# A change to a kernel

A Trainium2 kernel in raw Bass. Each change is traced through the code before it is run; then its result is given, and at the end why.

## The inputs

The reference program's inputs, by name, type and shape:

~~~text
x: float32 [16, 256, 256]
itok_B_0_6: int32 [16]
L0_cond_down_w: float32 [8, 256, 128]
L0_cond_down_b: float32 [8, 128]
L0_cond_up_w: float32 [8, 128, 256]
L0_cond_up_b: float32 [8, 256]
L0_cond_ln_g: float32 [8, 256]
L0_cond_ln_b: float32 [8, 256]
L0_ffn_gate_w: float32 [256, 8]
L0_ffn_gate_b: float32 [8]
L0_ffn_sh_w1: float32 [256, 1024]
L0_ffn_sh_b1: float32 [1024]
L0_ffn_sh_w2: float32 [1024, 256]
L0_ffn_sh_b2: float32 [256]
L0_ffn_ew1: float32 [8, 256, 1024]
L0_ffn_eb1: float32 [8, 1024]
L0_ffn_ew2: float32 [8, 1024, 256]
L0_ffn_eb2: float32 [8, 256]
~~~

## The kernel

This version passes the check below. Parts that the changes do not touch are left out, as marked.

~~~python
import itertools
from contextlib import ExitStack
import concourse.bass as bass
from concourse import mybir
F32 = mybir.dt.float32
F16 = mybir.dt.float16
I32 = mybir.dt.int32
U32 = mybir.dt.uint32
ALU = mybir.AluOpType
ACT = mybir.ActivationFunctionType
AX = mybir.AxisListType
B, S, D = 16, 256, 256
NE, I = 8, 1024
P = 128
NT = B * S // P
TS = 256
NX = 2 * B * S // TS - 1 + NE
REGION = B * S + TS
# ... lines 19 to 22 left out
RW = D + 4
NOWHERE = 1 << 20
KINDS = ["s"] * B + ["e"] * NX
NK = len(KINDS)
# ... lines 27 to 46 stand in the diff
def adaln_moe(nc, x, xt, ids, wpack, vecs, gnb, gate_w, gate_b, w1, w2, b1, b2, out):
    ctx = ExitStack()
    with ctx:
        def sb(name, shape, dt):
            return ctx.enter_context(nc.sbuf_tensor(name, shape, dt))
# ... lines 52 to 75 stand in the diff
        ixf = sb("ixf", [P, GT, 2], F32)
        Mq = sb("Mq", [P, 2, GT, NE], F32)
        Mh = sb("Mh", [P, 2, GT, NE], F16)
# ... lines 79 to 85 left out
        pos = sb("pos", [P, 2, NT], I32)
        ident = sb("ident", [P, P], F32)
# ... lines 88 to 94 left out
        b1t = sb("b1t", [P, NE + 1, 8], F32)
        mxs = sb("mxs", [P, NE + 3], F32)
        mxa = sb("mxa", [P, NE + 3], F32)
# ... lines 98 to 102 left out
        rs = sb("rs", [P, 2, 6, 4], F32)
        i_t = sb("i_t", [P, NX], I32)
# ... lines 105 to 138 stand in the diff
        small_max = sm[0:NE + 3, 10:11]
        def part(u):
            return sm[:, 16 + u % 2:17 + u % 2]
# ... lines 142 to 154 stand in the diff
            return acc[:, 2 * (b % OR):2 * (b % OR) + 2, :]
# ... lines 156 to 162 stand in the diff
        def bank_number(k, c):
            return (4 * k + c) % 3 if KINDS[k] == "s" else c
        def bank(k, c):
            return (*H, C)[bank_number(k, c)]
# ... lines 167 to 170 left out
        d_small, d_ids, d_pad, d_add = (sem("d_" + n) for n in ("small", "ids", "pad", "add"))
        d_x = [sem(f"d_x{i}") for i in range(OR)]
        d_out = [sem(f"d_out{i}") for i in range(OR)]
# ... lines 174 to 185 stand in the diff
        p_z, p_yp, p_xt, p_lg, p_rank = (sem("p_" + n) for n in ("z", "yp", "xt", "lg", "rank"))
        p_h, p_t, p_y = (sem("p_" + n) for n in ("h", "t", "y"))
        a_zT, a_nm, a_xlT, a_xhi = (sem("a_" + n) for n in ("zT", "nm", "xlT", "xhi"))
        a_sum, a_high, a_g, a_hh, a_ex, a_xgh = (sem("a_" + n) for n in ("sum", "high", "g", "hh", "ex", "xgh"))
# ... lines 190 to 205 stand in the diff
            eng.wait_ge(d_sc[b % LR], 64 * (b // LR + 1))
        def wait_out(eng, b):
            eng.wait_ge(d_out[b % OR], 16 * (b // OR + 1))
        def wait_evacuated(eng, k):
            if KINDS[k] == "s":
                eng.wait_ge(v_acc, k + 1)
            else:
# ... lines 213 to 223 stand in the diff
                    wait_out(sp, b - OR)
                sp.dma_start(acc2(b), x[b].rearrange("(j p) d -> p j d", p=P)).then_inc(d_x[b % OR], 16)
# ... lines 226 to 230 left out
            def load_xT(b):
                if b >= TR:
                    sp.wait_ge(p_z, b - TR + 1)
                sp.dma_start(xT[b % TR], xt[b].rearrange("p k n -> p (k n)")).then_inc(d_xT[b % TR], 16)
            def load_vec(b):
                if b >= VR:
# ... lines 237 to 287 stand in the diff
                sp.dma_start(out[b].rearrange("(j p) d -> p j d", p=P), acc2(b)).then_inc(d_out[b % OR], 16)
            def pad(row):
                sp.dma_start(xs_d[row, :].rearrange("(j p) d -> p j d", p=P), bc(padt[:, :, :], [P, 2, RW])).then_inc(d_pad, 16)
# ... lines 291 to 310 left out
            for s in range(STEPS):
                if s + 2 < B:
                    load_vec(s + 2)
                if s + 3 < B:
# ... lines 315 to 350 stand in the diff
        def gpsimd_program(pool):
            pool.memset(ident[:, :], 0.0).then_inc(q_set, 1)
# ... lines 353 to 389 left out
            def scatter(b):
                g = b // GB
                pool.wait_ge(v_pos, g + 1)
                pool.wait_ge(v_meta, 3 * (g + 1))
                pool.wait_ge(q_tok, g + 1)
                for j in range(2):
                    for q in range(2):
# ... lines 397 to 403 stand in the diff
                    affine(s - 2)
# ... lines 405 to 412 stand in the diff
                wait_params(pool, k)
                if n >= 4:
                    pool.wait_ge(v_yo, n - 3)
                for j in range(2):
                    pool.tensor_scalar(b2w[:, k % 4, j, :], b2t[:, k % 3, :], wsel[:, k % 4, 0, j:j + 1], None, ALU.mult).then_inc(q_b2w, 1)
# ... lines 418 to 439 stand in the diff
                    act.wait_ge(p_yp, b - 1)
                act.activation(zT[:, b % 2, :], Z, ACT.Relu, bias=wpk[b % AR][:, 512:513]).then_inc(a_zT, 1)
            def normalise(b):
                act.wait_ge(v_rs, b // 2 + 1)
                act.wait_ge(v_y, b + 1)
                for j in range(2):
                    y, at = yb[b % YR][:, j * D:(j + 1) * D], 2 * (b % 2) + j
# ... lines 447 to 453 left out
            def high_x(b):
                act.wait_ge(v_xs, 1)
                if b >= HR:
# ... lines 457 to 472 stand in the diff
                if KINDS[k] == "e":
# ... lines 474 to 476 left out
                for half in range(2):
                    ch = 2 * c + half
# ... lines 479 to 491 left out
            for s in range(STEPS):
# ... lines 493 to 507 left out
                if 0 <= s - 2 < B:
# ... lines 509 to 533 stand in the diff
            then_own(dve.memset(padt[:, :, :], 0.0))
            dve.memset(padt[:, :, D + 3:D + 4].bitcast(I32), NOWHERE).then_inc(v_padt, 1)
            def pow2(src, inverse, scale, tmp=TMP):
# ... lines 537 to 557 left out
            dve.tensor_copy(ones16[:, :], ones[:, :]).then_inc(v_c16, 1)
# ... lines 559 to 587 stand in the diff
                dve.wait_ge(q_xb, b + 1)
                dve.tensor_tensor(yb[b % YR], A[:, :], yb[b % YR], ALU.add).then_inc(v_y, 1)
                dve.wait_ge(v_y, b + 1)
                for j in range(2):
                    dve.bn_stats(st[:, b % 2, j, :], yb[b % YR][:, j * D:(j + 1) * D]).then_inc(v_own, 1)
                    n = next(own)
                dve.wait_ge(v_own, n)
                for j in range(2):
                    dve.bn_aggr(mv[:, b // 2 % 2, 2 * (b % 2) + j, :], st[:, b % 2, j, :]).then_inc(v_own, 1)
                    n = next(own)
                dve.wait_ge(v_own, n)
# ... lines 599 to 613 left out
            def low_x(b):
                dve.wait_ge(a_xhi, b + 1)
                if b >= HR:
                    dve.wait_ge(p_h, 4 * (b - HR + 1))
                dve.scalar_tensor_tensor(xTl[:, b % HR, :], T[:, :], XS, xTh[:, b % HR, :], ALU.mult, ALU.subtract).then_inc(v_xlo, 1)
# ... lines 619 to 632 left out
            def masks(g):
                shp = [P, GT, NE]
# ... lines 635 to 650 left out
            def positions(g):
                shp = [P, GT, NE]
# ... lines 653 to 661 left out
            def weights(g):
# ... lines 663 to 675 left out
                dve.tensor_tensor(m[:, :, 0:1], d.unsqueeze(2), s.unsqueeze(2), ALU.mult).then_inc(v_meta, 1)
# ... lines 677 to 702 stand in the diff
                if k >= 2:
                    dve.wait_ge(p_y, k - 1)
                if KINDS[k] == "e":
                    wait_params(dve, k)
                if act_splits(k, c):
                    dve.wait_ge(a_hh, hh_count(k, c))
                else:
                    dve.wait_ge(a_g, 8 * k + 2 * c + 2)
                    then_own(dve.tensor_scalar(hh[:, k % 2, dst], bank(k, c)[:, :], pr[:, 9:10], None, ALU.mult))
                dve.scalar_tensor_tensor(hl[:, k % 2, dst], bank(k, c)[:, :], pr[:, 9:10], hh[:, k % 2, dst],
                                         ALU.mult, ALU.subtract).then_inc(v_lo, 1)
            def low_tile(k):
                dve.wait_ge(a_xgh, k - FE + 1)
                dve.scalar_tensor_tensor(xgl[:, k % 2, :], TG[k % 2][:, :], XS, xgh[:, k % 2, :], ALU.mult, ALU.subtract).then_inc(v_xgl, 1)
# ... lines 717 to 731 left out
            def select(k):
                n = k - FE
                pr = prm_of(k)
# ... lines 735 to 744 left out
            for s in range(STEPS):
                k = s - LAG
                if s % 2 == 0 and 2 <= s <= B:
                    roots(s // 2 - 1)
                for g in group_due(s, 4):
# ... lines 750 to 787 stand in the diff
            pe.wait_ge(q_ident, 1)
            pe.matmul(T[0:NE + 3, 0:P], mxs[:, :], ident[:, :], start=True, stop=True).then_inc(p_mxr, 1)
            pe.wait_ge(v_mxd, 1)
# ... lines 791 to 800 stand in the diff
                if b:
# ... lines 802 to 808 left out
            def up(b):
# ... lines 810 to 817 stand in the diff
            def transpose_rows(b):
                pe.wait_ge(q_xl, b + 1)
# ... lines 820 to 840 left out
            def ranks(g):
# ... lines 842 to 847 left out
                for i in range(GT - 1):
                    pe.matmul(RANK[:, (i + 1) * NE:].rearrange("p (i e) -> p i e", e=NE), ones16[:, :],
                              bc(m[:, i:i + 1, :], [P, GT - 1 - i, NE]), start=False, stop=False)
                t = pe.matmul(RANK.rearrange("p (i e) -> p i e", e=NE), ones16[:, :], bc(Ch[:, g:g + 1, :], [P, GT, NE]), start=False, stop=True)
                if g == NG - 1:
# ... lines 853 to 870 stand in the diff
                else:
                    pe.wait_ge(v_lo, FORMER[k, c] + 1)
                for half in range(2):
# ... lines 874 to 880 stand in the diff
                n = k - FE
# ... lines 882 to 907 stand in the diff
                    gemm1(k, 0)
                if s < B:
                    down(s)
                if k >= 0:
# ... lines 912 to 917 stand in the diff
                    gemm1(k, 2)
                if 0 <= s - 3 < B:
# ... lines 920 to 939 stand in the diff
        block.scalar(scalar_program)
# ... lines 941 to 971 left out
~~~

## The check

Each version is built for the chip and then run in the instruction-level simulator with its race detector on. The run must end, and the outputs must be finite and agree with the reference within bounds. A version can fail by a data race, a semaphore race, a deadlock, NaN or inf, wrong values, a read of memory that it has not written, or a refusal by the build. The simulator fills memory that was never written with NaN and refuses most reads of bytes that still belong to an earlier tile.

## Change 1, to the kernel above

~~~diff
--- before.py
+++ after.py
@@ -27,20 +27,29 @@
 FE = B
 LAG = 6
 STEPS = B + LAG
-GB = 4
+GB = 2
 GT = 2 * GB
 NG = B // GB
-GR = 6
+GR = 4
 OR, YR, VR, AR, TR, LR, HR = 13, 5, 5, 3, 3, 8, 5
-UNITS = [(NE, 0), (NE, 1)] + [(e, m) for e in range(NE) for m in range(2)]
-NU = len(UNITS)
-UNIT_STEP = [0, 1, *range(3, NU + 1)]
+NS = 3
+PT = 2 * B * S // NE // TS
+PW = 8192
+NU = 2 + 2 * NE
+SHARED_STEP = (2, 3)
+def unit_of(p, m):
+    return 2 + 2 * p + m
+def position_at(n):
+    return min(NE - 1, n // PT)
+def expert_units(n, m, late):
+    p, rest = divmod(n + late, PT)
+    return [unit_of(p, m)] if rest == 0 and 1 <= p < NE else []
 def act_splits(k, c):
-    return KINDS[k] == "s" and c % 2 == 1
+    return c == 3 or KINDS[k] == "s" and c == 1
 def hh_count(k, c):
     return sum(act_splits(i, j) for i in range(k + 1) for j in range(4) if (i, j) <= (k, c))
-def units_at(s):
-    return [u for u in range(NU) if UNIT_STEP[u] == s]
+def shared_at(s):
+    return [u for u in range(2) if SHARED_STEP[u] == s]
 def group_due(s, late):
     g, rest = divmod(s - late - (GB - 1), GB)
     return [g] if rest == 0 and 0 <= g < NG else []
@@ -52,24 +61,23 @@
         def sem(name):
             return ctx.enter_context(nc.semaphore(name))
         xs_d = nc.dram_tensor("xs_sorted", (ROWS, RW), F32, kind="Internal").ap()
-        ws_d = nc.dram_tensor("w_split", (NE, 2, P, 2 * 2048), F16, kind="Internal").ap()
-        prm_d = nc.dram_tensor("prm", (NE, P, 16), F32, kind="Internal").ap()
         out_rows = out.rearrange("b s d -> (b s) d")
-        acc = sb("acc", [P, 2 * OR, D], F32)
-        xl = sb("xl", [P, 2 * LR, RW], F32)
-        xTh = sb("xTh", [P, HR, 2 * TS], F16)
-        xTl = sb("xTl", [P, HR, 2 * TS], F16)
-        wsh = sb("wsh", [P, 2, 2, 2048], F16)
-        we = sb("we", [P, 2, 2, 2, 2048], F16)
-        stage = sb("stage", [P, 4, 2048], F32)
+        arena = sb("arena", [P, NE * PW], F16)
+        stage = sb("stage", [P, NS, 2048], F32)
         hh = sb("hh", [P, 2, 2048], F16)
         hl = sb("hl", [P, 2, 2048], F16)
-        scr = sb("scr", [P, 10500], F32)
+        xg = sb("xg", [P, GR, 2, RW], F32)
+        xgh = sb("xgh", [P, 2, 512], F16)
+        xgl = sb("xgl", [P, 2, 512], F16)
+        yo = sb("yo", [P, 2, 2, D], F32)
+        b2t = sb("b2t", [P, 3, D], F32)
+        b2w = sb("b2w", [P, 4, 2, D], F32)
+        tok = sb("tok", [P, 4, 2], I32)
         padt = sb("padt", [P, 1, RW], F32)
         b2s = sb("b2s", [P, D], F32)
-        prm = sb("prm_t", [P, 3, 16], F32)
-        prms = sb("prms", [P, 16], F32)
-        prmw = sb("prmw", [P, 2, 16], F32)
+        prm = sb("prm_t", [P, 3, 12], F32)
+        prms = sb("prms", [P, 12], F32)
+        prmp = sb("prmp", [P, NE, 12], F32)
         Lt = sb("Lt", [P, GT, NE], F32)
         MX = sb("MX", [P, GT, 8], F32)
         ix8 = sb("ix8", [P, GT, 8], U32)
@@ -105,34 +113,46 @@
         r_iota = sb("r_iota", [P, NE], F32)
         ebase = sb("ebase", [P, NE], F32)
         r_tile = sb("r_tile", [1, 2, NX], F32)
+        key = sb("key", [P, 2, NE], F32)
+        gt = sb("gt", [P, NE, NE], F32)
+        vals = sb("vals", [P, 3, NE], F32)
+        sel = sb("sel", [P, 3, NE, NE], F32)
+        srt = sb("srt", [P, 3, NE], F32)
         ce = sb("ce", [1, 8, NE], F32)
         ci = sb("ci", [1, 2, NE], I32)
-        etab = sb("etab", [1, 2, NX], I32)
+        dl = sb("dl", [1, 3, NE], F32)
+        etab = sb("etab", [1, 4, NX], I32)
+        utab = sb("utab", [1, NE], I32)
         ptab = sb("ptab", [1, NE], I32)
         wsel = sb("wsel", [P, 4, 2, 2], F32)
-        def views(at, width, n):
-            return [scr[:, a:a + width] for a in range(at, at + n * width, width)]
-        wpk = views(0, 513, AR)
-        xT = views(1540, 512, TR)
-        yb = views(3076, 512, YR)
-        xlT = scr[:, 5636:6148]
-        vec = views(6148, 3 * D, VR)
-        zT = scr[:, 9988:10500].rearrange("p (s d) -> p s d", s=2)
-        xg = scr[:, 0:2 * GR * RW].rearrange("p (s j d) -> p s j d", s=GR, j=2)
-        xgh = scr[:, 3120:3632].bitcast(F16).rearrange("p (s n) -> p s n", s=2)
-        xgl = scr[:, 3632:4144].bitcast(F16).rearrange("p (s n) -> p s n", s=2)
-        yo = scr[:, 4144:5168].rearrange("p (s j d) -> p s j d", s=2, j=2)
-        b2t = scr[:, 5168:5936].rearrange("p (s d) -> p s d", s=3)
-        ge = scr[0:1, 3076:3076 + 2 * NX * NE].rearrange("p (a t e) -> p a t e", a=2, e=NE)
-        ef = scr[0:1, 3800:3800 + 2 * NX].rearrange("p (a t) -> p a t", a=2)
-        b2w = scr[:, 5936:7984].rearrange("p (s j d) -> p s j d", s=4, j=2)
+        spare = b2w[0:1, :, :, :].rearrange("p s j d -> p (s j d)")
+        ge = spare[:, 0:NX * NE].rearrange("p (t e) -> p t e", e=NE)
+        gd = spare[:, NX * NE:4 * NX * NE].rearrange("p (i t e) -> p i t e", i=3, e=NE)
+        ef = spare[:, 4 * NX * NE:4 * NX * NE + 3 * NX].rearrange("p (i t) -> p i t", i=3)
+        words = arena[:, :].bitcast(F32)
+        taken = itertools.accumulate((VR * 3 * D, YR * 512, 512, 512, AR * 513, TR * 512, 2 * LR * RW, HR * 256, HR * 256,
+                                      2 * OR * D, PW // 2), initial=PW // 2)
+        def views(width, n):
+            at = next(taken)
+            return [words[:, a:a + width] for a in range(at, at + n * width, width)]
+        vec = views(3 * D, VR)
+        yb = views(512, YR)
+        zT = views(512, 1)[0].rearrange("p (s d) -> p s d", s=2)
+        xlT = views(512, 1)[0]
+        wpk = views(513, AR)
+        xT = views(512, TR)
+        xl = views(2 * LR * RW, 1)[0].rearrange("p (i d) -> p i d", d=RW)
+        xTh = views(HR * 256, 1)[0].bitcast(F16).rearrange("p (i n) -> p i n", i=HR)
+        xTl = views(HR * 256, 1)[0].bitcast(F16).rearrange("p (i n) -> p i n", i=HR)
+        acc = views(2 * OR * D, 1)[0].rearrange("p (i d) -> p i d", d=D)
+        wsh = views(PW // 2, 1)[0].bitcast(F16).rearrange("p (m h n) -> p m h n", m=2, h=2)
         H = [ctx.enter_context(nc.psum_tensor(f"H{i}", [P, 512], F32)) for i in range(3)]
         Y = [ctx.enter_context(nc.psum_tensor(f"Y{i}", [P, 512], F32)) for i in range(2)]
         A = ctx.enter_context(nc.psum_tensor("A", [P, 512], F32))
         T = ctx.enter_context(nc.psum_tensor("T", [P, 512], F32))
         C = ctx.enter_context(nc.psum_tensor("C", [P, 512], F32))
         TG = (A, T)
-        Z, RANK, COUNT, BOUND, LG = C[:, 0:256], T[:, 0:64], T[:, 64:72], A[:, 0:P], C[:, 0:2 * NE]
+        Z, RANK, COUNT, LG = C[:, 0:256], T[:, 0:GT * NE], T[:, 64:72], C[:, 0:2 * NE]
         XS, XI, XM = sm[:, 0:1], sm[:, 1:2], sm[:, 2:3]
         HI_, TMP, WI, HB = sm[:, 3:4], sm[:, 4:5], sm[:, 5:6], sm[:, 6:7]
         XN, GM, TMP2 = sm[:, 7:8], sm[:, 8:9], sm[:, 9:10]
@@ -142,13 +162,21 @@
         def scale_of(u):
             return sm[:, 12 + u % 2:13 + u % 2]
         def unit_dst(u):
-            ex, m = UNITS[u]
-            if ex == NE:
-                return wsh[:, m, :, :]
-            return we[:, u % 4 // 2, u % 2, :, :]
+            if u < 2:
+                return wsh[:, u, :, :]
+            return arena[:, (u - 2) * (PW // 2):(u - 1) * (PW // 2)].rearrange("p (h n) -> p h n", h=2)
         def unit_prm(u):
-            ex, _ = UNITS[u]
-            return prms if ex == NE else prmw[:, ex % 2, :]
+            return prms if u < 2 else prmp[:, (u - 2) // 2, :]
+        def bound_of(u):
+            if u < 2:
+                return A[:, 0:P]
+            n = bound_tile(u)
+            return (T if n < 0 else TG[n % 2])[:, 0:P]
+        def bound_tile(u):
+            p, m = divmod(u - 2, 2)
+            return PT * (p - 1) + 1 + m if p else -1
+        def bounds_ahead(n):
+            return 4 + sum(bound_tile(u) <= n for u in range(4, NU))
         def prm_of(k):
             return prms if KINDS[k] == "s" else prm[:, k % 3, :]
         def acc2(b):
@@ -156,7 +184,7 @@
         def rows_of(b):
             return xl[:, 2 * (b % LR):2 * (b % LR) + 2, :]
         def meta_of(g):
-            at = GT * (g % 2)
+            at = GT * (g % (LR // GB))
             return xl[:, at:at + GT, D:RW]
         def bc(ap, shape):
             return ap.broadcast_to(shape)
@@ -174,12 +202,9 @@
         d_wp = [sem(f"d_wp{i}") for i in range(AR)]
         d_xT = [sem(f"d_xT{i}") for i in range(TR)]
         d_vec = [sem(f"d_vec{i}") for i in range(VR)]
-        d_st = [sem(f"d_st{i}") for i in range(4)]
-        d_ws = [sem(f"d_ws{i}") for i in range(4)]
-        d_pw = [sem(f"d_pw{i}") for i in range(2)]
+        d_st = [sem(f"d_st{i}") for i in range(NS)]
+        d_b1 = [sem(f"d_b1{i}") for i in range(2)]
         d_sc = [sem(f"d_sc{i}") for i in range(LR)]
-        d_w1 = [sem(f"d_w1{i}") for i in range(2)]
-        d_w2 = [sem(f"d_w2{i}") for i in range(2)]
         d_xg = [sem(f"d_xg{i}") for i in range(GR)]
         d_pr = [sem(f"d_pr{i}") for i in range(3)]
         p_mxr, p_mxb, p_sum = (sem("p_" + n) for n in ("mxr", "mxb", "sum"))
@@ -190,16 +215,14 @@
         v_own = sem("v_own")
         v_padt, v_c16, v_mxs, v_mxd, v_xs, v_y, v_rs, v_xlo, v_L = (
             sem("v_" + n) for n in ("padt", "c16", "mxs", "mxd", "xs", "y", "rs", "xlo", "L"))
-        v_scale, v_low, v_M, v_C, v_sc, v_A, v_pos, v_meta, v_ends, v_etab = (
-            sem("v_" + n) for n in ("scale", "low", "M", "C", "sc", "A", "pos", "meta", "ends", "etab"))
+        v_scale, v_low, v_M, v_C, v_sc, v_A, v_pos, v_meta, v_ends, v_utab, v_etab = (
+            sem("v_" + n) for n in ("scale", "low", "M", "C", "sc", "A", "pos", "meta", "ends", "utab", "etab"))
         v_lo, v_xgl, v_acc, v_yo, v_sel = (sem("v_" + n) for n in ("lo", "xgl", "acc", "yo", "sel"))
         q_set, q_ident, q_tri, q_iota = (sem("q_" + n) for n in ("set", "ident", "tri", "iota"))
-        q_xb, q_b2s, q_yg, q_xl, q_acc, q_tok, q_b2w = (
-            sem("q_" + n) for n in ("xb", "b2s", "yg", "xl", "acc", "tok", "b2w"))
-        def wait_stored(eng, u):
-            eng.wait_ge(d_ws[u % 4], 16 * ((u - 2) // 4 + 1))
+        q_xb, q_b2s, q_yg, q_xl, q_acc, q_tok, q_b2w, q_own = (
+            sem("q_" + n) for n in ("xb", "b2s", "yg", "xl", "acc", "tok", "b2w", "own"))
         def wait_staged(eng, u):
-            eng.wait_ge(d_st[u % 4], 16 * (u // 4 + 1))
+            eng.wait_ge(d_st[u % NS], 16 * (u // NS + 1))
         def wait_vec(eng, b):
             eng.wait_ge(d_vec[b % VR], 16 * (b // VR + 1))
         def wait_scattered(eng, b):
@@ -213,11 +236,11 @@
                 eng.wait_ge(v_yo, k - FE + 1)
         def wait_params(eng, k):
             eng.wait_ge(d_pr[k % 3], 32 * ((k - FE) // 3 + 1))
-        def stage_source(u):
-            ex, m = UNITS[u]
-            if m == 0:
-                return w1[ex].rearrange("(k p) n -> p k n", p=P), stage[:, u % 4, :].rearrange("p (k n) -> p k n", k=2)
-            return w2[ex].rearrange("(k p) n -> p k n", p=P), stage[:, u % 4, :].rearrange("p (k n) -> p k n", k=8)
+        def stage_pair(u, expert):
+            slot = stage[:, u % NS, :]
+            if u % 2 == 0:
+                return w1[expert].rearrange("a (k p) n -> p (a k) n", p=P), slot.rearrange("p (k n) -> p k n", k=2)
+            return w2[expert].rearrange("a (k p) n -> p (a k) n", p=P), slot.rearrange("p (k n) -> p k n", k=8)
         def sync_program(sp):
             def load_x(b):
                 if b >= OR:
@@ -237,51 +260,40 @@
                     sp.wait_ge(q_xl, b - VR + 1)
                 r = sp.value_load(idt[0:1, b:b + 1], min_val=0, max_val=NE - 1)
                 sp.dma_start(vec[b % VR], vecs[bass.ds(r, 1), :].broadcast_to([P, 3 * D])).then_inc(d_vec[b % VR], 16)
-            def load_stage(u):
-                if u >= 4:
-                    sp.wait_ge(v_low, u - 3)
-                src, dst = stage_source(u)
-                sp.dma_start(dst, src).then_inc(d_st[u % 4], 16)
-            def store_unit(u):
-                ex, m = UNITS[u]
-                sp.wait_ge(v_low, u + 1)
-                sp.dma_start(ws_d[ex, m, :, :], unit_dst(u).rearrange("p h n -> p (h n)")).then_inc(d_ws[u % 4], 16)
-                if m == 1:
-                    sp.wait_ge(v_scale, u + 1)
-                    sp.dma_start(prm_d[ex, :, :], prmw[:, ex % 2, :]).then_inc(d_pw[ex % 2], 16)
+            def load_shared(u):
+                src, dst = stage_pair(u, slice(NE, NE + 1))
+                sp.dma_start(dst, src).then_inc(d_st[u % NS], 16)
+            def load_unit(u):
+                p, m = divmod(u - 2, 2)
+                sp.wait_ge(v_utab, 1)
+                if u >= NS:
+                    sp.wait_ge(v_low, u - NS + 1)
+                r = sp.value_load(utab[0:1, p:p + 1], min_val=0, max_val=NE - 1)
+                src, dst = stage_pair(u, bass.ds(r, 1))
+                sp.dma_start(dst, src).then_inc(d_st[u % NS], 16)
+                if m == 0:
+                    sp.dma_start(prmp[:, p, 0:8], b1[:, bass.ds(r, 1), :].rearrange("p a n -> p (a n)")).then_inc(d_b1[p % 2], 16)
             def load_tile_x(k):
                 n = k - FE
                 sp.wait_ge(v_etab, 1)
                 sp.wait_ge(d_pad, 16 * (NE + 1))
                 if n >= GR:
-                    sp.wait_ge(d_add, 32 * (n - GR + 1))
+                    sp.wait_ge(p_t, n - GR + 1)
+                    sp.wait_ge(v_sel, n - GR + 1)
+                    sp.wait_ge(q_own, n - GR + 1)
                 for b in range(B - LR, B):
                     wait_scattered(sp, b)
-                r = sp.value_load(etab[0:1, 1, n:n + 1], min_val=0, max_val=NE * REGION)
+                r = sp.value_load(etab[0:1, 3, n:n + 1], min_val=0, max_val=NE * REGION)
                 sp.dma_start(xg[:, k % GR, :, :], xs_d[bass.ds(r, TS), :].rearrange("(j p) d -> p j d", p=P)).then_inc(d_xg[k % GR], 16)
-            def load_weights(k, m):
+            def load_params(k):
                 n = k - FE
                 sp.wait_ge(v_etab, 1)
-                if n < 2:
-                    for u in range(NU - 4, NU):
-                        wait_stored(sp, u)
-                elif m == 0:
-                    sp.wait_ge(p_h, 4 * (k - 1))
-                else:
-                    sp.wait_ge(p_y, k - 1)
-                r = sp.value_load(etab[0:1, 0, n:n + 1], min_val=0, max_val=NE - 1)
-                sp.dma_start(we[:, k % 2, m, :, :].rearrange("p h n -> p (h n)"),
-                             ws_d[bass.ds(r, 1), m, :, :].rearrange("a p n -> p (a n)")).then_inc((d_w1 if m == 0 else d_w2)[k % 2], 16)
-            def load_params(k):
-                n = k - FE
-                if n == 0:
-                    sp.wait_ge(v_etab, 1)
-                    sp.wait_ge(d_pw[0], 16 * NE // 2)
-                    sp.wait_ge(d_pw[1], 16 * NE // 2)
+                sp.wait_ge(v_scale, unit_of(position_at(n), 1) + 1)
                 if n >= 3:
                     wait_evacuated(sp, k - 3)
-                r = sp.value_load(etab[0:1, 0, n:n + 1], min_val=0, max_val=NE - 1)
-                sp.dma_start(prm[:, k % 3, :], prm_d[bass.ds(r, 1), :, :].rearrange("a p n -> p (a n)")).then_inc(d_pr[k % 3], 16)
+                p = sp.value_load(etab[0:1, 1, n:n + 1], min_val=0, max_val=NE - 1)
+                sp.dma_start(prm[:, k % 3, :], prmp[:, bass.ds(p, 1), :].rearrange("p a n -> p (a n)")).then_inc(d_pr[k % 3], 16)
+                r = sp.value_load(etab[0:1, 2, n:n + 1], min_val=0, max_val=NE - 1)
                 sp.dma_start(b2t[:, k % 3, :], b2[bass.ds(r, 1), :].broadcast_to([P, D])).then_inc(d_pr[k % 3], 16)
             def store_out(b):
                 sp.wait_ge(v_acc, b + 1)
@@ -315,36 +327,36 @@
                     load_x(s + 3)
                     load_xT(s + 3)
                 if s < 2:
-                    load_stage(s + 2)
-                for u in units_at(s - 3):
-                    if u + 4 < NU:
-                        load_stage(u + 4)
-                    if u >= 2:
-                        store_unit(u)
-                if 0 <= s - LAG - 2 < B - 4:
+                    load_shared(s)
+                if 0 <= s - LAG - 2 and s < STEPS - 3:
                     store_out(s - LAG - 2)
                 if s + 3 < B:
                     load_adapter(s + 3)
+            load_unit(2)
+            load_unit(3)
             sp.wait_ge(v_ends, 1)
             for e in range(NE):
                 r = sp.value_load(ptab[0:1, e:e + 1], min_val=0, max_val=NE * REGION - TS)
                 pad(bass.ds(r, TS))
-            for k in (FE, FE + 1):
-                load_params(k)
-                load_weights(k, 0)
-                load_weights(k, 1)
+            store_out(B - 5)
+            load_unit(4)
+            store_out(B - 4)
             for k in (FE, FE + 1):
                 load_tile_x(k)
-            for b in range(B - 4, B):
-                store_out(b)
+            load_params(FE)
+            store_out(B - 3)
+            store_out(B - 2)
+            load_unit(5)
+            store_out(B - 1)
             for k in range(FE, NK):
+                n = k - FE
+                if k + 1 < NK:
+                    load_params(k + 1)
                 if k + 2 < NK:
-                    load_weights(k + 2, 0)
                     load_tile_x(k + 2)
-                if k > FE and k + 1 < NK:
-                    load_weights(k + 1, 1)
-                if k + 2 < NK:
-                    load_params(k + 2)
+                for u in expert_units(n, 0, 6) + expert_units(n, 1, 5):
+                    if u >= 6:
+                        load_unit(u)
             for b in range(B - OR, B):
                 wait_out(sp, b)
             sp.wait_ge(d_add, 32 * NX)
@@ -397,7 +409,7 @@
                         pool.indirect_dma_start(xs_d, bass.IndirectOffsetOnAxis(pos[:, q, 2 * b + j:2 * b + j + 1], 0),
                                                 rows_of(b)[:, j, :], None).then_inc(d_sc[b % LR], 16)
             sums(0)
-            for s in range(B + 2 * GB):
+            for s in range(B + 2 * GB + 2):
                 if s + 1 < B:
                     sums(s + 1)
                 if 0 <= s - 2 < B:
@@ -405,8 +417,14 @@
                     residual(s - 2)
                 for g in group_due(s, 4):
                     tokens(g)
-                if 0 <= s - 2 * GB + 1 < B:
-                    scatter(s - 2 * GB + 1)
+                if 0 <= s - 2 * GB - 2 < B:
+                    scatter(s - 2 * GB - 2)
+            def keep_tokens(k):
+                n = k - FE
+                pool.wait_ge(d_xg[k % GR], 16 * (n // GR + 1))
+                if n >= 4:
+                    pool.wait_ge(d_add, 32 * (n - 3))
+                pool.tensor_copy(tok[:, k % 4, :].unsqueeze(2), xg[:, k % GR, :, D + 3:D + 4].bitcast(I32)).then_inc(q_own, 1)
             def weigh_bias(k):
                 n = k - FE
                 pool.wait_ge(v_sel, n + 1)
@@ -418,22 +436,22 @@
             def add_rows(k):
                 n = k - FE
                 pool.wait_ge(v_yo, n + 1)
+                pool.wait_ge(q_own, n + 1)
                 if n:
                     pool.wait_ge(d_add, 32 * n)
                 for j in range(2):
-                    pool.indirect_dma_start(out_rows, bass.IndirectOffsetOnAxis(xg[:, k % GR, j, D + 3:D + 4].bitcast(I32), 0), yo[:, k % 2, j, :],
+                    pool.indirect_dma_start(out_rows, bass.IndirectOffsetOnAxis(tok[:, k % 4, j:j + 1], 0), yo[:, k % 2, j, :],
                                             None, bounds_check=B * S - 1, oob_is_err=False, compute_op=ALU.add).then_inc(d_add, 16)
+            keep_tokens(FE)
             weigh_bias(FE)
             for b in range(B - OR, B):
                 wait_out(pool, b)
             for k in range(FE + 1, NK):
+                keep_tokens(k)
                 weigh_bias(k)
                 add_rows(k - 1)
             add_rows(NK - 1)
         def scalar_program(act):
-            for u in range(2):
-                src, dst = stage_source(u)
-                act.dma_start(dst, src).then_inc(d_st[u % 4], 16)
             def relu(b):
                 act.wait_ge(p_z, b + 1)
                 if b >= 2:
@@ -457,16 +475,24 @@
                     act.wait_ge(p_h, 4 * (b - HR + 1))
                 act.activation(xTh[:, b % HR, :], T[:, :], ACT.Copy, scale=XS).then_inc(a_xhi, 1)
             def unit_sums(u):
-                if u >= 6:
-                    wait_stored(act, u - 4)
                 wait_staged(act, u)
                 if u >= 2:
                     act.wait_ge(p_sum, u - 1)
-                act.activation(unit_dst(u)[:, 0, :], stage[:, u % 4, :], ACT.Abs, accum_out=part(u)).then_inc(a_sum, 1)
+                if u == unit_of(1, 0):
+                    act.wait_ge(q_xl, B)
+                    act.wait_ge(v_y, B)
+                if u == unit_of(2, 0):
+                    act.wait_ge(p_y, B)
+                    act.wait_ge(v_acc, B)
+                    for b in range(B - OR, B):
+                        wait_out(act, b)
+                    for b in range(B - LR, B):
+                        wait_scattered(act, b)
+                act.activation(unit_dst(u)[:, 0, :], stage[:, u % NS, :], ACT.Abs, accum_out=part(u)).then_inc(a_sum, 1)
             def unit_high(u):
                 act.wait_ge(a_sum, u + 1)
                 act.wait_ge(v_scale, u + 1)
-                act.activation(unit_dst(u)[:, 0, :], stage[:, u % 4, :], ACT.Copy, scale=scale_of(u)).then_inc(a_high, 1)
+                act.activation(unit_dst(u)[:, 0, :], stage[:, u % NS, :], ACT.Copy, scale=scale_of(u)).then_inc(a_high, 1)
             def gelu(k, c):
                 pr = prm_of(k)
                 act.wait_ge(p_h, 4 * k + c + 1)
@@ -509,25 +535,36 @@
                     normalise(s - 2)
                 if k >= 0:
                     gelu(k, 2)
-                for u in units_at(s - 2):
+                for u in shared_at(s - 2):
                     unit_high(u)
-                for u in units_at(s):
+                for u in shared_at(s):
                     unit_sums(u)
+                if s == STEPS - 2:
+                    unit_sums(unit_of(0, 0))
+                if s == STEPS - 1:
+                    unit_high(unit_of(0, 0))
                 if k >= 0:
                     gelu(k, 3)
+                if s == STEPS - 2:
+                    unit_sums(unit_of(0, 1))
             high_tile(FE)
             for k in range(FE, NK):
+                n = k - FE
                 for c in range(4):
                     gelu(k, c)
                 if k + 1 < NK:
                     high_tile(k + 1)
+                if n == 0:
+                    unit_high(unit_of(0, 1))
+                for u in expert_units(n, 0, 2) + expert_units(n, 1, 1):
+                    unit_high(u)
+                for u in expert_units(n, 0, 4) + expert_units(n, 1, 3):
+                    unit_sums(u)
         def vector_program(dve):
             own = itertools.count(1)
             def then_own(instruction):
                 instruction.then_inc(v_own, 1)
                 dve.wait_ge(v_own, next(own))
-            dve.memset(prmw[:, :, :], 0.0).then_inc(v_own, 1)
-            next(own)
             dve.memset(Ch[:, 0, :], 0.0).then_inc(v_C, 1)
             dve.memset(Cf[:, :], 0.0).then_inc(v_own, 1)
             next(own)
@@ -559,29 +596,41 @@
             dve.wait_ge(q_iota, 1)
             then_own(dve.tensor_copy(r_iota[:, :], i_t[:, 0:NE]))
             then_own(dve.tensor_scalar(ebase[:, :], r_iota[:, :], float(REGION), None, ALU.mult))
+            dve.tensor_scalar(key[:, 0, :], r_iota[:, :], -1.0, float(NE - 1), ALU.mult, ALU.add).then_inc(v_own, 1)
+            next(own)
+            dve.tensor_copy(vals[:, 0, :], r_iota[:, :]).then_inc(v_own, 1)
+            next(own)
+            dve.tensor_copy(vals[:, 1, :], mxa[:, 0:NE]).then_inc(v_own, 1)
+            next(own)
+            dve.memset(dl[:, 0, 0:NE - 1], 1.0).then_inc(v_own, 1)
+            next(own)
+            dve.memset(dl[:, 0:2, NE - 1:NE], 0.0).then_inc(v_own, 1)
+            next(own)
+            dve.memset(dl[:, 2, NE - 1:NE], 2.0 * NE * REGION).then_inc(v_own, 1)
+            next(own)
             then_own(dve.tensor_copy(r_tile[:, 0, :], i_t[0:1, :]))
             then_own(dve.tensor_scalar(r_tile[:, 1, :], r_tile[:, 0, :], float(TS), None, ALU.mult))
             def unit_scale(u):
-                ex, m = UNITS[u]
+                p, m = divmod(u - 2, 2)
                 pr = unit_prm(u)
                 dve.wait_ge(p_sum, u + 1)
-                if ex < NE and ex >= 2 and m == 0:
-                    dve.wait_ge(d_pw[ex % 2], 16 * (ex // 2))
-                then_own(dve.tensor_reduce(GM, BOUND, AX.X, ALU.max))
+                then_own(dve.tensor_reduce(GM, bound_of(u), AX.X, ALU.max))
                 then_own(pow2(GM, WI, scale_of(u)))
                 if m == 0:
-                    if ex < NE:
-                        then_own(dve.tensor_copy(pr[:, 0:8], b1t[:, ex, :]))
-                        then_own(dve.memset(pr[:, 11:12], float(ex)))
+                    bias_max = mxa[:, NE:NE + 1]
+                    if p >= 0:
+                        dve.wait_ge(d_b1[p % 2], 16 * (p // 2 + 1))
+                        then_own(dve.tensor_copy(pr[:, 11:12], srt[:, 0, p:p + 1]))
+                        bias_max = srt[:, 1, p:p + 1]
                     then_own(dve.tensor_scalar(pr[:, 8:9], WI, XI, None, ALU.mult))
-                    then_own(dve.tensor_scalar(HB, GM, XN, mxa[:, ex:ex + 1], ALU.mult, ALU.add))
+                    then_own(dve.tensor_scalar(HB, GM, XN, bias_max, ALU.mult, ALU.add))
                     pow2(HB, HI_, pr[:, 9:10], TMP2).then_inc(v_scale, 1)
                 else:
                     dve.tensor_scalar(pr[:, 10:11], WI, HI_, None, ALU.mult).then_inc(v_scale, 1)
                 dve.wait_ge(v_scale, u + 1)
             def unit_low(u):
                 dve.wait_ge(a_high, u + 1)
-                dve.scalar_tensor_tensor(unit_dst(u)[:, 1, :], stage[:, u % 4, :], scale_of(u), unit_dst(u)[:, 0, :],
+                dve.scalar_tensor_tensor(unit_dst(u)[:, 1, :], stage[:, u % NS, :], scale_of(u), unit_dst(u)[:, 0, :],
                                          ALU.mult, ALU.subtract).then_inc(v_low, 1)
             def statistics(b):
                 dve.wait_ge(p_yp, b + 1)
@@ -677,26 +726,48 @@
                 dve.tensor_tensor(m[:, :, 1:2], p2.unsqueeze(2), s.unsqueeze(2), ALU.mult).then_inc(v_meta, 1)
                 dve.tensor_copy(m[:, :, 2:3], ixf[:, :, 0:1]).then_inc(v_meta, 1)
             def tables():
-                n, top = ce[:, 0, :], ce[:, 1, :]
-                dve.tensor_copy(n, COUNT[0:1, :]).then_inc(v_own, 1)
-                dve.wait_ge(v_own, next(own))
-                dve.tensor_tensor(ptab[:, :], n, ebase[0:1, :], ALU.add).then_inc(v_ends, 1)
-                then_own(dve.tensor_scalar(ci[:, 0, :], n, float(TS - 1), None, ALU.add))
+                shp, top = [P, NE, NE], ce[:, 1, :]
+                then_own(dve.tensor_copy(vals[:, 2, :], COUNT))
+                dve.tensor_tensor(ptab[:, :], vals[0:1, 2, :], ebase[0:1, :], ALU.add).then_inc(v_ends, 1)
+                then_own(dve.scalar_tensor_tensor(key[:, 1, :], vals[:, 2, :], float(NE), key[:, 0, :], ALU.mult, ALU.add))
+                then_own(dve.tensor_tensor(gt[:, :, :], bc(key[:, 1:2, :], shp), bc(key[:, 1, :].unsqueeze(2), shp), ALU.is_gt))
+                then_own(dve.reduce_sum(key[:, 1, :], gt[:, :, :], AX.X))
+                then_own(dve.tensor_tensor(gt[:, :, :], bc(key[:, 1:2, :], shp), bc(r_iota[:, :].unsqueeze(2), shp), ALU.is_equal))
+                for i in range(3):
+                    dve.tensor_tensor(sel[:, i, :, :], gt[:, :, :], bc(vals[:, i:i + 1, :], shp), ALU.mult).then_inc(v_own, 1)
+                    n = next(own)
+                dve.wait_ge(v_own, n)
+                then_own(dve.reduce_sum(srt[:, :, :], sel[:, :, :, :], AX.X))
+                dve.tensor_copy(utab[:, :], srt[0:1, 0, :]).then_inc(v_utab, 1)
+                then_own(dve.tensor_scalar(ci[:, 0, :], srt[0:1, 2, :], float(TS - 1), None, ALU.add))
                 then_own(dve.tensor_scalar(ci[:, 1, :], ci[:, 0, :], 8, None, ALU.arith_shift_right))
                 then_own(dve.tensor_copy(top, ci[:, 1, :]))
                 for a, c, h in ((1, 2, 1), (2, 3, 2), (3, 4, 4)):
                     dve.tensor_tensor(ce[:, c, h:], ce[:, a, h:], ce[:, a, :NE - h], ALU.add).then_inc(v_own, 1)
                     next(own)
                     then_own(dve.tensor_copy(ce[:, c, :h], ce[:, a, :h]))
-                then_own(dve.tensor_scalar(ce[:, 5, :], top, -float(TS), float(REGION), ALU.mult, ALU.add))
+                then_own(dve.tensor_tensor(ce[:, 5, :], ce[:, 4, :], top, ALU.subtract))
+                then_own(dve.tensor_scalar(ce[:, 6, :], srt[0:1, 0, :], float(REGION), None, ALU.mult))
+                then_own(dve.scalar_tensor_tensor(ce[:, 7, :], ce[:, 5, :], -float(TS), ce[:, 6, :], ALU.mult, ALU.add))
+                dve.tensor_tensor(dl[:, 1, 0:NE - 1], srt[0:1, 0, 1:NE], srt[0:1, 0, 0:NE - 1], ALU.subtract).then_inc(v_own, 1)
+                next(own)
+                dve.tensor_tensor(dl[:, 2, 0:NE - 1], ce[:, 7, 1:NE], ce[:, 7, 0:NE - 1], ALU.subtract).then_inc(v_own, 1)
+                next(own)
                 shp = [1, NX, NE]
-                then_own(dve.tensor_tensor(ge[:, 0, :, :], bc(r_tile[:, 0, :].unsqueeze(2), shp), bc(ce[:, 4, :].unsqueeze(1), shp), ALU.is_ge))
-                then_own(dve.tensor_tensor(ge[:, 1, :, :], ge[:, 0, :, :], bc(ce[:, 5, :].unsqueeze(1), shp), ALU.mult))
-                then_own(dve.reduce_sum(ef[:, :, :], ge[:, :, :, :], AX.X))
-                then_own(dve.tensor_tensor(ef[:, 1, :], ef[:, 1, :], r_tile[:, 1, :], ALU.add))
-                dve.tensor_scalar(etab[:, 0, :], ef[:, 0, :], float(NE - 1), None, ALU.min).then_inc(v_own, 1)
+                then_own(dve.tensor_tensor(ge[:, :, :], bc(r_tile[:, 0, :].unsqueeze(2), shp), bc(ce[:, 4, :].unsqueeze(1), shp), ALU.is_ge))
+                for i in range(3):
+                    dve.tensor_tensor(gd[:, i, :, :], ge[:, :, :], bc(dl[:, i:i + 1, :], shp), ALU.mult).then_inc(v_own, 1)
+                    n = next(own)
+                dve.wait_ge(v_own, n)
+                then_own(dve.reduce_sum(ef[:, :, :], gd[:, :, :, :], AX.X))
+                dve.tensor_scalar(etab[:, 0, :], ef[:, 0, :], float(PW), None, ALU.mult).then_inc(v_own, 1)
                 next(own)
-                dve.tensor_scalar(etab[:, 1, :], ef[:, 1, :], float(NE * REGION), None, ALU.min).then_inc(v_etab, 1)
+                dve.tensor_copy(etab[:, 1, :], ef[:, 0, :]).then_inc(v_own, 1)
+                next(own)
+                dve.tensor_scalar(etab[:, 2, :], ef[:, 1, :], srt[0:1, 0, 0:1], None, ALU.add).then_inc(v_own, 1)
+                next(own)
+                then_own(dve.scalar_tensor_tensor(ef[:, 2, :], ef[:, 2, :], ce[:, 7, 0:1], r_tile[:, 1, :], ALU.add, ALU.add))
+                dve.tensor_scalar(etab[:, 3, :], ef[:, 2, :], float(NE * REGION), None, ALU.min).then_inc(v_etab, 1)
             def split_h(k, c):
                 pr = prm_of(k)
                 dst = slice(c * 512, (c + 1) * 512)
@@ -750,38 +821,51 @@
                     positions(g)
                 if k >= 0:
                     split_h(k, 0)
-                if s < B:
-                    statistics(s)
-                if k >= 0:
-                    split_h(k, 1)
-                if 0 <= s - 3 < B:
-                    low_x(s - 3)
                 for g in group_due(s, 4):
                     weights(g)
                     if g == NG - 1:
                         tables()
                 if k >= 0:
+                    split_h(k, 1)
+                if 0 <= s - 3 < B:
+                    low_x(s - 3)
+                if s < B:
+                    statistics(s)
+                if s == STEPS - 1:
+                    unit_low(unit_of(0, 0))
+                if k >= 0:
                     split_h(k, 2)
-                for u in units_at(s - 2):
-                    unit_low(u)
-                if k >= 0:
-                    split_h(k, 3)
                 if 0 <= s - 3 < B:
                     top_two(s - 3)
                 for g in group_due(s, 3):
                     masks(g)
-                for u in units_at(s - 1):
+                if k >= 0:
+                    split_h(k, 3)
+                for u in shared_at(s - 2):
+                    unit_low(u)
+                for u in shared_at(s - 1):
                     unit_scale(u)
+                if s == STEPS - 2:
+                    unit_scale(unit_of(0, 0))
+                if s == STEPS - 1:
+                    unit_scale(unit_of(0, 1))
+                    low_tile(FE)
                 if k >= 1:
                     evacuate(k - 1)
-            low_tile(FE)
             for k in range(FE, NK + 1):
+                n = k - FE
                 if k < NK:
                     for c in range(4):
                         split_h(k, c)
                     select(k)
                 if k + 1 < NK:
                     low_tile(k + 1)
+                if n == 0:
+                    unit_low(unit_of(0, 1))
+                for u in expert_units(n, 0, 2) + expert_units(n, 1, 1):
+                    unit_low(u)
+                for u in expert_units(n, 0, 3) + expert_units(n, 1, 2):
+                    unit_scale(u)
                 evacuate(k - 1)
         def tensor_program(pe):
             pe.wait_ge(v_mxs, 1)
@@ -791,10 +875,13 @@
             pe.matmul(T[:, 0:NE + 3], ones[0:NE + 3, :], mxd[:, :], start=True, stop=True).then_inc(p_mxb, 1)
             def unit_bound(u):
                 pe.wait_ge(a_sum, u + 1)
-                pe.wait_ge(v_y, min(UNIT_STEP[u] + 2, B))
+                if u < 2:
+                    pe.wait_ge(v_y, SHARED_STEP[u] + 2)
+                elif u < 4:
+                    pe.wait_ge(v_utab, 1)
                 if u:
                     pe.wait_ge(v_scale, u)
-                pe.matmul(BOUND, part(u).broadcast_to([P, P]), ident[:, :], start=True, stop=True).then_inc(p_sum, 1)
+                pe.matmul(bound_of(u), part(u).broadcast_to([P, P]), ident[:, :], start=True, stop=True).then_inc(p_sum, 1)
             def down(b):
                 pe.wait_ge(d_wp[b % AR], 16 * (b // AR + 1))
                 pe.wait_ge(d_xT[b % TR], 16 * (b // TR + 1))
@@ -810,8 +897,9 @@
                 pe.wait_ge(a_zT, b + 1)
                 if b:
                     pe.wait_ge(v_y, b)
-                if b >= 2:
-                    pe.wait_ge(v_scale, sum(at + 1 < b for at in UNIT_STEP))
+                ahead = sum(at + 1 < b for at in SHARED_STEP)
+                if ahead:
+                    pe.wait_ge(v_scale, ahead)
                 for j in range(2):
                     t = pe.matmul(A[:, j * D:(j + 1) * D], zT[:, b % 2, j * P:(j + 1) * P], wpk[b % AR][:, 256:512], start=True, stop=True)
                 t.then_inc(p_yp, 1)
@@ -853,18 +941,24 @@
                     pe.wait_ge(v_C, NG + 1)
                     t = pe.matmul(COUNT, ones16[:, :], Ch[:, NG, :], start=True, stop=True)
                 t.then_inc(p_rank, 1)
-            def halves(k):
+            register = {}
+            def find_weights(k):
+                n = k - FE
+                pe.wait_ge(v_etab, 1)
+                register[k] = pe.value_load(etab[0:1, 0, n:n + 1], min_val=0, max_val=(NE - 1) * PW)
+            def weights_of(k, m, h, at, width):
                 if KINDS[k] == "s":
-                    return xTh[:, k % HR, :], xTl[:, k % HR, :], [[wsh[:, m, h, :] for h in range(2)] for m in range(2)]
-                return xgh[:, k % 2, :], xgl[:, k % 2, :], [[we[:, k % 2, m, h, :] for h in range(2)] for m in range(2)]
+                    return wsh[:, m, h, at:at + width]
+                return arena[:, bass.ds(register[k] + ((2 * m + h) * 2048 + at), width)]
             def gemm1(k, c):
-                xh, xo, W = halves(k)
                 if KINDS[k] == "s":
+                    xh, xo = xTh[:, k % HR, :], xTl[:, k % HR, :]
                     pe.wait_ge(v_xlo, k + 1)
-                    pe.wait_ge(v_low, 2)
+                    pe.wait_ge(v_low, 1)
                 else:
+                    xh, xo = xgh[:, k % 2, :], xgl[:, k % 2, :]
                     pe.wait_ge(v_xgl, k - FE + 1)
-                    pe.wait_ge(d_w1[k % 2], 16 * ((k - FE) // 2 + 1))
+                    pe.wait_ge(v_low, unit_of(position_at(k - FE), 0) + 1)
                 if FORMER[k, c] is None:
                     if KINDS[k] == "e":
                         pe.wait_ge(v_L, B)
@@ -874,7 +968,7 @@
                     col = (2 * c + half) * P
                     terms = [(q, h, v) for q in range(2) for h, v in ((0, xh), (0, xo), (1, xh))]
                     for i, (q, h, v) in enumerate(terms):
-                        t = pe.matmul(bank(k, c)[:, half * 256:(half + 1) * 256], W[0][h][:, q * 1024 + col:q * 1024 + col + P],
+                        t = pe.matmul(bank(k, c)[:, half * 256:(half + 1) * 256], weights_of(k, 0, h, q * 1024 + col, P),
                                       v[:, q * 256:(q + 1) * 256], start=i == 0, stop=i == 5)
                 t.then_inc(p_h, 1)
             def turn(k):
@@ -882,26 +976,30 @@
                 pe.wait_ge(d_xg[k % GR], 16 * (n // GR + 1))
                 if n >= 2:
                     pe.wait_ge(v_xgl, n - 1)
+                    pe.wait_ge(v_scale, bounds_ahead(n - 2))
+                elif n == 1:
+                    pe.wait_ge(v_scale, 4)
                 else:
-                    pe.wait_ge(v_scale, NU)
-                    pe.wait_ge(v_etab, 1)
+                    pe.wait_ge(v_y, B)
                 for j in range(2):
                     for q in range(2):
                         t = pe.transpose(TG[k % 2][:, q * 256 + j * P:q * 256 + (j + 1) * P], xg[:, k % GR, j, q * P:(q + 1) * P], ident[:, :])
                 t.then_inc(p_t, 1)
-            def gemm2(k):
-                _, _, W = halves(k)
-                pe.wait_ge(v_lo, 4 * k + 4)
-                if k >= 2:
-                    wait_evacuated(pe, k - 2)
-                if KINDS[k] == "e":
-                    pe.wait_ge(d_w2[k % 2], 16 * ((k - FE) // 2 + 1))
-                for j in range(2):
-                    for ch in range(8):
-                        for n, (hx, h) in enumerate(((hh, 0), (hh, 1), (hl, 0))):
-                            t = pe.matmul(Y[k % 2][:, j * D:(j + 1) * D], hx[:, k % 2, ch * 256 + j * P:ch * 256 + (j + 1) * P],
-                                          W[1][h][:, ch * D:(ch + 1) * D], start=ch == 0 and n == 0, stop=ch == 7 and n == 2)
-                t.then_inc(p_y, 1)
+            def gemm2(k, j):
+                if j == 0:
+                    pe.wait_ge(v_lo, 4 * k + 4)
+                    if k >= 2:
+                        wait_evacuated(pe, k - 2)
+                    if KINDS[k] == "s":
+                        pe.wait_ge(v_low, 2)
+                    else:
+                        pe.wait_ge(v_low, unit_of(position_at(k - FE), 1) + 1)
+                for ch in range(8):
+                    for n, (hx, h) in enumerate(((hh, 0), (hh, 1), (hl, 0))):
+                        t = pe.matmul(Y[k % 2][:, j * D:(j + 1) * D], hx[:, k % 2, ch * 256 + j * P:ch * 256 + (j + 1) * P],
+                                      weights_of(k, 1, h, ch * D, D), start=ch == 0 and n == 0, stop=ch == 7 and n == 2)
+                if j == 1:
+                    t.then_inc(p_y, 1)
             for s in range(STEPS):
                 k = s - LAG
                 if k >= 0:
@@ -912,6 +1010,8 @@
                     gemm1(k, 1)
                 if 0 <= s - 3 < B:
                     transpose_rows(s - 3)
+                if s == STEPS - 1:
+                    unit_bound(unit_of(0, 1))
                 if s < B:
                     up(s)
                 if k >= 0:
@@ -920,20 +1020,30 @@
                     logits(s - 3)
                 if k >= 0:
                     gemm1(k, 3)
-                for u in units_at(s - 1):
+                for u in shared_at(s - 1):
                     unit_bound(u)
+                if s == STEPS - 2:
+                    unit_bound(unit_of(0, 0))
                 if k >= 1:
-                    gemm2(k - 1)
+                    gemm2(k - 1, 0)
                 for g in group_due(s, 3):
                     ranks(g)
-            turn(FE)
+                if s == STEPS - 1:
+                    turn(FE)
+                if k >= 1:
+                    gemm2(k - 1, 1)
             for k in range(FE, NK + 1):
+                n = k - FE
                 if k < NK:
+                    find_weights(k)
                     for c in range(4):
                         gemm1(k, c)
+                    for u in expert_units(n, 0, 3) + expert_units(n, 1, 2):
+                        unit_bound(u)
                 if k + 1 < NK:
                     turn(k + 1)
-                gemm2(k - 1)
+                gemm2(k - 1, 0)
+                gemm2(k - 1, 1)
         block = ctx.enter_context(nc.Block())
         block.sync(sync_program)
         block.gpsimd(gpsimd_program)
~~~

### Trace

1. Hunks in order.
- Constants: GB=2, GT=4, NG=8, GR=4, NS=3, PT=4, PW=8192, NU=18. NX=39, FE=16 and STEPS=22 are unchanged. `act_splits` is now true for c==3 on expert tiles.
- Buffers: `arena` [P,65536] f16 replaces acc/xl/xTh/xTl/wsh/we/scr. New tiles are xg, xgh, xgl, yo, b2t, b2w, tok and prmp.
- New key/gt/vals/sel/srt/dl/utab; ge/gd/ef live in b2w; phase-one views are cut from the arena.
- unit_dst, bound_of (A, T, TG), bounds_ahead, meta_of.
- Semaphores: d_b1, v_utab and q_own added; d_ws, d_pw, d_w1 and d_w2 removed.
- SP: load_shared, load_unit, load_params from `prmp[:, bass.ds(p, 1), :]`, new tail order.
- Pool: scatter lag, keep_tokens.
- ACT, DVE and PE: units scheduled inside the expert loop, a new tables(), register-offset weights, gemm2 split by j.

2. Arena layout in words (32768 in all; a position is 4096 words).
- Views start at 4096: vec to 7936, yb 10496, zT 11008, xlT 11520, wpk 13059, xT 14595.
- RW=260, so xl is 4160 words, to 18755. xTh 20035, xTl 21315, acc 6656 words to 27971, wsh to 32067. This fits.
- Position 0 overlays nothing.
- Unit 4 (4096–6144) and unit 5 overlay vec and the first 256 words of yb[0]. unit_sums(4) waits q_xl≥16 and v_y≥16. yb[0] was last used by b=15.
- Unit 5 is summed after the gelus of expert tile n=1. The Pool readers are covered by q_xl≥16 if affine is the last reader; those lines are left out.
- unit_sums(6) waits p_y, v_acc, the outs and the scatters before the remaining views are overwritten.

3. Unit schedule for position p.
- m=0: sums at n=4p-4, bound and scale at 4p-3, high and low at 4p-2. m=1 is one trip later.
- bound_tile(u)=4(p-1)+1+m gives 4p-3+m, which matches.
- Tile n uses position at most n//4, because counts are sorted and sum to 8192. If the actual position exceeded n//4, some of the first positions would hold fewer than 4 tiles. That can happen only for later positions, after larger earlier ones, so the cumulative count stays ≥4(p+1). The v_low waits suffice.

4. Deadlock question at the phase change.
- SP: load_unit(2) waits v_utab. load_unit(3) waits v_low≥1, and load_unit(4) waits v_low≥2; both come from the shared units at steps 4 and 5.
- tables() has g=7 due at s-4-1=14, so s=19. Its ranks come at s=18.
- SP's loop stores only for s<19, so b≤10. v_acc≥11 comes from evacuate(10) at s=17. No cycle here.
- Pool: tokens(7) at s=19, scatter(15) at s=21 with range 22. Complete.
- ACT s=20: unit_sums(2), then gelu(14,3), then unit_sums(3). These need p_sum≥1 and ≥2, both long met.
- PE s=20: unit_bound(2) comes after gemm1(14,3). DVE s=20 has unit_scale(2), then evacuate(13), which needs gemm2(13); that follows the bound on PE.
- PE s=21: unit_bound(3) needs a_sum≥4 and v_scale≥3, both from s=20. turn(FE) needs d_xg.
- SP before load_tile_x(FE): store_out(11) and store_out(12) need v_acc≥13, from evacuate(12) at s=19. The pads and scatters do not depend on later PE work.
- DVE s=21: low_tile(FE) waits a_xgh≥1 ahead of evacuate(14). ACT's high_tile(FE) follows gelu(15,3), needs turn(FE), and turn precedes gemm2(14,1). The chain resolves.
- load_params(FE) waits v_scale≥4, from s=21. store_out(15) needs evacuate(15), which follows split_h(FE) and select(FE); those need params(FE), already issued.

5. Expert loop, n=0 and n=1.
- DVE at n=0: low_tile(17), unit_low(3), evacuate(15). PE at n=0: gemm1(16), turn(17) with v_scale≥4, gemm2(15).
- load_unit(5) waits v_low≥3, given at s=21.
- ACT at n=1: unit_sums(5) needs p_sum≥4, met.
- PE at n=1: unit_bound(4) waits a_sum≥5 and v_scale≥4.
- SP at k=16: load_params(17) needs v_scale≥4. Later load_params(k+1) for n+1=4 needs v_scale≥6, from DVE at n=2.
- load_unit(6) is issued at n=2 and waits v_low≥4. load_unit(7) at n=3 waits v_low≥5, from n=2. Both are available.
- unit_sums(6) at n=4 finds its stage loaded.

6. PSUM question for the bounds.
- Bound 4 writes TG[1]=T at n=1, after gemm1(17) waited v_xgl≥2, so low_tile(17) has read T. high_tile(17) is ordered before it through a_xgh.
- turn(19) next writes T and waits bounds_ahead(1)=5, which covers scale(4).
- Bound 5 writes A at n=2, and turn(20) waits bounds_ahead(2)=6. Closed.
- Bound 2 writes T at s=20. T was read by tables (COUNT, closed by v_utab) and by low_x(15) at s=18, earlier on DVE than tables. Bound 3 waits v_scale≥3.
- turn(FE) uses TG[0]=A and waits v_y≥16.
- Shared bounds at s=3 and 4 wait v_y≥4 and ≥5, matching up(3) and up(4). up(4) waits v_scale≥1 and up(5) waits ≥2. DVE scale(0) is at s=3. Closed.

7. ge/gd/ef in b2w.
- The size is 4·312+117=1365 ≤ 2048 words.
- The first b2w write waits v_sel≥1, which DVE gives after tables.
- etab rows 0–2 increment v_own but are not each waited on their own. The then_own that follows waits the running count, which includes them. The dl writes are covered the same way.

8. The d_b1 semaphores.
- Position p+2's b1 load is issued after load_unit's wait on v_low≥u-2.
- For p=2, u=6 waits v_low≥4, which follows unit_scale(2)'s wait of 16 on DVE. No two transfers on one semaphore overlap.
- For d_st, a reload waits v_low of the slot's previous unit, so those are ordered too.

9. prmp and load_params.
- Columns 0:8 come by DMA; 8, 9 and 11 from scale m=0; 10 from m=1. All are covered by the v_scale wait.
- The source offset is a register with range 0..7. The actual position is written per step 3.
- The dynamic source may be tracked as covering all of prmp, in which case it would overlap later scale writes. The same applies to PE's register reads of `arena`. The Trainium skill does not say how the detector treats them.

10. tok and xg reuse.
- keep_tokens waits d_xg and d_add≥32(n-3), which frees tok slot k%4.
- load_tile_x waits p_t, v_sel and q_own, covering the three readers of xg.
- add_rows waits q_own for its same-engine read.
- q_own increments in Pool order, with a d_xg wait between them.

11. gemm2 split at s=21.
- The Y group j=0 completes with stop before ranks and turn, which use other banks.
- hh/hl reuse waits p_y≥k-1, which is still given after j=1.
- For c==3 on expert tiles ACT writes hh; its wait on p_y lies in left-out lines 479–491.

12. Legality and space.
- The arena is 128 KiB, stage 24, hh/hl 16, xg 8.1, xgh/xgl 4, yo 4, b2t 3, b2w 8. That is about 195 KiB, plus small tables (sel 768 B, gt 256 B, padt 1 KiB, b2s 1 KiB) against about 208. The left-out tiles prevent a full sum.
- gemm1's stationary operand now has a register-held start, and 39 PE value_loads are kept in `register`. The Trainium skill does not say whether LDWEIGHTS accepts that, or how many registers there are.
- meta_of: GT·(g%4) gives rows 0, 4, 8, 12, which match rows_of for b=2g.

13. Weighing. No printed line yields a cycle or an unordered pair on these traces. The riskiest new access is PE's register-offset read of `arena` against ACT/DVE unit writes. It is closed by `pe.wait_ge(v_low, unit_of(position_at(k - FE), 0) + 1)` and its m=1 twin. A build refusal on dynamic weights or space, and a race in unseen lines, remain possible. A pass is the forecast.

Verdict before the run: it passes the check (chance of passing: 57 in 100).

### Result

The version passed the check. It also gave the right result on a Trainium2 chip.

## Why change 1 passed

A near version read memory that it had not written, or went out of bounds:

~~~text
RuntimeError: Attempt to read data for sbuf tensor prmp (id: 21) accessed memory that's partially uninitialized
~~~

From that version to this one:

~~~diff
--- before.py
+++ after.py
@@ -76,7 +76,7 @@
         padt = sb("padt", [P, 1, RW], F32)
         b2s = sb("b2s", [P, D], F32)
-        prm = sb("prm_t", [P, 3, 16], F32)
-        prms = sb("prms", [P, 16], F32)
-        prmp = sb("prmp", [P, NE, 16], F32)
+        prm = sb("prm_t", [P, 3, 12], F32)
+        prms = sb("prms", [P, 12], F32)
+        prmp = sb("prmp", [P, NE, 12], F32)
         Lt = sb("Lt", [P, GT, NE], F32)
         MX = sb("MX", [P, GT, 8], F32)
~~~

The most fragile new access is the copy in `load_params`: `sp.dma_start(prm[:, k % 3, :], prmp[:, bass.ds(p, 1), :]...)`. It reads a whole row of `prmp`, every column, so every column must have been written. The rule comes from the check and the message: the simulator refuses such a row copy when it reads memory that was never written.

The writers are few. The `b1` DMA in `load_unit` fills `prmp[:, p, 0:8]`. `unit_scale` with m == 0 fills `pr[:, 8:9]`, `pr[:, 9:10]` and `pr[:, 11:12]`, and with m == 1 fills `pr[:, 10:11]`. That is columns 0 to 11, twelve in all. The old staging tile was 16 wide and was protected by `dve.memset(prmw[:, :, :], 0.0)`, which this change removes.

The line that keeps it right is `prmp = sb("prmp", [P, NE, 12], F32)`, with `prm_t` cut to 12 to match. `sp.wait_ge(v_scale, unit_of(position_at(n), 1) + 1)` orders the copy after both scale steps of the position.

The near version kept 16 columns. Columns 12 to 15 then had no printed writer, and the row copy, likely the read the message means, met "prmp ... partially uninitialized". No printed line reads columns past 11 of `prm`, so harm on the chip from that version is unlikely; not run.

The trace in hindsight. Step 9 decided it: its list of writers covers columns 0 to 11, the full width of `prmp`, though it never named the removed memset, and step 13 ranked `arena` as riskier. Step 3's "That can happen only for later positions" is loosely worded: a later position may hold fewer than four tiles, but counts sorted downwards and summing to 8192 give the first p+1 positions at least 4(p+1) tiles, so the position of tile n never exceeds n//4, as the step concludes. Step 5's "load_unit(7) at n=3" holds. Steps 2, 11 and 12 rested on left-out lines. The passes, simulator and chip, settle the doubts on space, register-offset weights, 39 `value_load`s on PE and the dynamic reads.

To carry over. When a change removes the memset of a parameter tile that a DMA copies row by row, list the columns that the remaining instructions write and compare them with the tile's declared width. Each copied column needs a writer ordered before the copy.
